# Two attention layers and two routed expert layers over 2048 tokens

A Trainium2 kernel in raw Bass, and a series of changes to it. Each change is traced through the code, then its result is given.

The kernel runs four stages on 8 samples of 256 tokens: attention A, whose weights come from a square-root, logarithm and exponential chain, a routed expert layer, attention B with rotary position tables and a row maximum, and a second expert layer. Each engine has its own program, and `meet` joins all five between phases by counting `s_phase`. In `samples_a` PE fills PSUM unit by unit, DVE clamps and forms ratios into the ring `xr`, ACT and GpSimd work in the ring `rr`, and PE multiplies each finished chunk with `vt` in `pv_a`. Counting semaphores such as `s_R`, `s_S`, `s_W` and `s_pv` order the engines chunk by chunk, and further counts guard the reuse of ring slots and PSUM banks.

## The inputs

The reference program's inputs, by name, type and shape:

~~~text
L0_attn_a_x: float32 [8, 256, 128]
L0_attn_a_Wq: float32 [128, 128]
L0_attn_a_Wk: float32 [128, 128]
L0_attn_a_Wv: float32 [128, 128]
L0_attn_a_Wo: float32 [128, 128]
L0_attn_b_qkv_w: float32 [384, 128]
L0_attn_b_qkv_b: float32 [384]
L0_attn_b_proj_w: float32 [128, 128]
L0_attn_b_proj_b: float32 [128]
L0_ffn_router_w: float32 [64, 128]
L0_ffn_e_bias: float32 [64]
L0_ffn_Wg: float32 [64, 128, 64]
L0_ffn_Wu: float32 [64, 128, 64]
L0_ffn_Wd: float32 [64, 64, 128]
L0_ffn_SWg: float32 [128, 128]
L0_ffn_SWu: float32 [128, 128]
L0_ffn_SWd: float32 [128, 128]
~~~

## The kernel

This version passes the check below. Parts that the changes do not touch are left out, as marked.

~~~python
from contextlib import ExitStack
import concourse.bass as bass
from concourse import mybir
F32 = mybir.dt.float32
F32R = mybir.dt.float32r
ALU = mybir.AluOpType
ACT = mybir.ActivationFunctionType
AX_X = mybir.AxisListType.X
P = 128
B, N = 8, 256
T = B * N
TILES = T // P
H, HD = 16, 8
E, I = 64, 64
PAIRS = E // 2
GROUPS = 4
GT = T // GROUPS
GTILES = GT // P
LT = 2 * GTILES
UNITS = H // 2
CHUNKS = H // 4
MT = N // P
UC = 2 * MT * N
VW = 32
VH = HD + 1
VB = H * VH + VW - VH + 1
R_MAX = 1e6
R_OVER = float(2 ** 20)
A_MOST = 1e12
BIG = float(2 ** 100)
FF_TOK = 512
FF_STEPS = T // FF_TOK
SCALE_B = HD ** -0.5
AHEAD = UNITS + 3
CR_GRP, CR_SCR = 2, 16
CR_WS, CR_HL, CR_H, CR_YD = 1, 2, 1, FF_STEPS
ROUTE_SCALE = 2.5
C_ID, C_HS, C_ROT, C_COS, C_SIN, C_END = 0, 128, 144, 272, 784, 1296
class Steps:
    def __init__(self, eng, sem):
        self.eng, self.sem, self.n = eng, sem, 0
    def do(self, ins):
        ins.then_inc(self.sem, 1)
        self.n += 1
    def sync(self):
        self.eng.wait_ge(self.sem, self.n)
def hybrid(nc, x, consts, wA, wB, bqk, brow, rwT, wexp, out):
    ctx = ExitStack()
    def sem(name):
        return ctx.enter_context(nc.semaphore(name))
    c_d = nc.dram_tensor("routing_coefficients", [E, T], F32, kind="Internal").ap()
    with ctx:
        def keep(name, shape, dt=F32):
            return ctx.enter_context(nc.sbuf_tensor(name, shape, dt))
        X = keep("X", [P, TILES, P])
# ... lines 56 to 67 left out
        S_QH, S_QL, S_KH, S_KL = range(4)
# ... lines 69 to 73 left out
        ps = ctx.enter_context(nc.psum_tensor("ps", [P, 8 * 512], F32))
        def bank(n, k=1):
            return ps[:, 512 * n:512 * (n + k)]
        with ExitStack() as att:
            def sb(name, shape, dt=F32):
                return att.enter_context(nc.sbuf_tensor(name, shape, dt))
# ... lines 80 to 82 left out
            with ExitStack() as att_a:
                def sa(name, shape, dt=F32):
                    return att_a.enter_context(nc.sbuf_tensor(name, shape, dt))
                gk = sa("gk", [P, CHUNKS, T], F32R)
                gq = sa("gq", [P, T], F32R)
                with ExitStack() as pre:
                    def sp_(name, shape, dt=F32):
                        return pre.enter_context(nc.sbuf_tensor(name, shape, dt))
# ... lines 91 to 98 left out
                    sqk = sp_("sqk", [P, GT])
                    qh = [sp_(f"qh{g}", [P, GT], F32R) for g in range(2)]
                    ql = [sp_(f"ql{g}", [P, GT], F32R) for g in range(2)]
                    kh = [sp_(f"kh{g}", [P, GT], F32R) for g in range(2)]
                    kl = [sp_(f"kl{g}", [P, GT], F32R) for g in range(2)]
                    tab = [sp_(f"tab{g}", [P, 2 * GTILES * H, 8], F32R) for g in range(2)]
                    tabT = [sp_(f"tabT{k}", [P, GT], F32R) for k in range(2)]
                    an = sp_("an", [P, 2 * GTILES * H])
                    an_abs = sp_("an_abs", [P, 2 * GTILES * H])
                    an_rec = sp_("an_rec", [P, 2 * GTILES * H])
                    an_cls = sp_("an_cls", [P, 2 * GTILES * H, 2])
                    an_hl = sp_("an_hl", [P, 2 * GTILES * H, 2], F32R)
                XR, RR = 4, 5
                xr = sa("xr", [P, XR, 2 * UC])
                rr = sa("rr", [P, RR, 2 * UC])
                osb = sa("osb", [P, CHUNKS, N])
                rden = sa("rden", [P, MT, H])
                otok = sa("otok", [P, MT, P])
                oT = sa("oT", [P, N])
            with ExitStack() as att_b:
                def sb_(name, shape, dt=F32):
                    return att_b.enter_context(nc.sbuf_tensor(name, shape, dt))
                q2 = [sb_(f"q2{k}", [P, CHUNKS, N], F32R) for k in range(2)]
                mx = sb_("mx", [P, CHUNKS, 4, MT])
                mtok = sb_("mtok", [P, MT, P], F32R)
                mxT = sb_("mxT", [P, N], F32R)
                mxs = sb_("mxs", [P, CHUNKS, P], F32R)
                with ExitStack() as pre_b:
                    def pb_(name, shape, dt=F32):
                        return pre_b.enter_context(nc.sbuf_tensor(name, shape, dt))
# ... lines 129 to 152 left out
        with ExitStack() as ffn:
            def sb(name, shape, dt=F32):
                return ffn.enter_context(nc.sbuf_tensor(name, shape, dt))
# ... lines 156 to 163 left out
            with ExitStack() as rtr:
                def sr(name, shape, dt=F32):
                    return rtr.enter_context(nc.sbuf_tensor(name, shape, dt))
# ... lines 167 to 188 left out
            h1 = [sb(f"h1{s}", [P, FF_TOK]) for s in range(2)]
            hf = [sb(f"hf{s}", [P, FF_TOK]) for s in range(2)]
            hh = [sb(f"hh{s}", [P, FF_TOK], F32R) for s in range(4)]
            hl = [sb(f"hl{s}", [P, FF_TOK], F32R) for s in range(4)]
            yT = sb("yT", [P, T])
        s_x = [sem(f"x_group_loaded{g}") for g in range(GROUPS)]
        s_id = sem("identity_loaded")
        s_wa = sem("a_weights_loaded")
        s_in = sem("late_inputs_loaded")
        s_bin = sem("b_inputs_loaded")
        s_out = sem("output_stored")
        s_phase = sem("phase_done")
        s_mark = sem("wait_carrier")
        s_eps = sem("eps_ready")
        s_blk = sem("blocks_ready")
        s_sel = sem("selectors_ready")
        s_wn = sem("natural_weights_ready")
        s_vone = sem("v_ones_ready")
        s_stat = sem("stats_ready")
        s_std = sem("std_ready")
        s_xn = sem("xn_ready")
        s_xnT = sem("xnT_in_psum")
        s_xT = sem("xT_ready")
        s_qk = sem("qk_in_psum")
        s_v = sem("v_in_psum")
# ... lines 214 to 294 left out
        def meet(eng, n):
            eng.sem_inc(s_phase, 1)
            eng.wait_ge(s_phase, 5 * n)
# ... lines 298 to 372 left out
        def _(pe):
# ... lines 374 to 405 left out
            def select_half(half, steps):
                for n, (table, src) in enumerate(steps):
                    for c in (2 * half, 2 * half + 1):
                        last = mm(bank(4 + c), table[rows(c), :, :].rearrange("p j r -> p (j r)"), src[rows(c), :],
                                  start=(n == 0), stop=(n == len(steps) - 1), tile_position=(32 * c, 0))
                last.then_inc((s_selL, s_selR)[half], 1)
            def select_a(g):
                pe.wait_ge(s_tab, g + 1)
                if g == 0:
                    pe.wait_ge(s_sel, 2)
                else:
                    pe.wait_ge(s_outL, 4 * g)
                for k in range(2):
                    for t in range(GTILES):
# ... lines 420 to 427 left out
                if g >= 1:
                    pe.wait_ge(s_outR, 3 * g)
                pe.wait_ge(s_tq, g + 1)
                pe.wait_ge(s_tk, g + 1)
                select_half(0, q_steps)
                select_half(1, q_steps)
                pe.wait_ge(s_outL, 4 * g + 1)
                select_half(0, k_steps)
                pe.wait_ge(s_outR, 3 * g + 1)
                select_half(1, k_steps)
                pe.wait_ge(s_outL, 4 * g + 2)
                for v in range(4):
                    if v == 2:
                        pe.wait_ge(s_outR, 3 * g + 2)
                    last = mm(bank(4 + v), gks[:, v * P:(v + 1) * P], tabT[1][:, :])
                    if v % 2 == 1:
                        last.then_inc((s_selL, s_selR)[v // 2], 1)
                pe.wait_ge(s_outL, 4 * g + 3)
                mm(bank(4), gqs[:, :], tabT[0][:, :]).then_inc(s_selL, 1)
            def prepare_a():
                project_a(0)
                norms_a(0)
                for g in range(GROUPS):
                    if g + 1 < GROUPS:
                        project_a(g + 1)
                        norms_a(g + 1)
                    select_a(g)
# ... lines 455 to 481 left out
            def pv_a(s, c):
                C = CHUNKS * s + c
                pe.wait_ge(s_W, C + 1)
                if c == 0 and s >= 1:
                    pe.wait_ge(s_ev, s)
                pv(s, c, rr[:, C % RR, :], 4).then_inc(s_pv, 1)
            def o_token_major(s):
                pe.wait_ge(s_ev, s + 1)
                if s >= 1:
                    pe.wait_ge(s_ores, s)
                for m in range(MT):
                    for c in range(CHUNKS):
# ... lines 494 to 500 left out
            def o_projected(s):
                pe.wait_ge(s_oTs, s + 1)
                for m in range(MT):
                    last = mm(bank(7)[:, m * P:(m + 1) * P], oT[:, m * P:(m + 1) * P], wa[:, 3 * P:4 * P])
                last.then_inc(s_wo, 1)
            def samples_a():
                diff(0)
                recip(0)
                for s in range(B + 2):
                    for u in range(UNITS):
                        U = s * UNITS + u
                        if U + 1 < B * UNITS:
                            diff(U + 1)
                            recip(U + 1)
                        if u % 2 == 0 and 0 <= 4 * s - 5 + u // 2 < CHUNKS * B:
                            C = 4 * s - 5 + u // 2
                            pv_a(C // CHUNKS, C % CHUNKS)
                        if 2 <= s:
                            if u == 3:
                                o_token_major(s - 2)
                            elif u == 5:
                                o_transposed(s - 2)
                            elif u == 7:
                                o_projected(s - 2)
            def rope_tables():
                pe.wait_ge(s_perm, 1)
                mm(bank(5), perm[:, 0, :], cstb[:, C_COS:C_COS + GT])
                mm(bank(6), perm[:, 0, :], cstb[:, C_SIN:C_SIN + GT])
                for r in range(2):
                    last = mm(bank(7)[:, 2 * r:2 * r + 2], perm[:, r, :], bqk_s[:, :])
                last.then_inc(s_nat, 1)
            def project_b(g):
                G = GROUPS + g
# ... lines 534 to 552 left out
            def select_b(g):
# ... lines 554 to 557 left out
                L0, R0 = 4 * GROUPS + 2 * g, 3 * GROUPS + 2 * g
                pe.wait_ge(s_outL, L0)
                select_half(0, q_steps)
                pe.wait_ge(s_outR, R0)
                select_half(1, q_steps)
                pe.wait_ge(s_outL, L0 + 1)
                select_half(0, k_steps)
                pe.wait_ge(s_outR, R0 + 1)
                select_half(1, k_steps)
            def prepare_b():
                rope_tables()
                project_b(0)
                pe.wait_ge(s_natc, 2)
                for g in range(GROUPS):
                    if g + 1 < GROUPS:
                        project_b(g + 1)
                    select_b(g)
# ... lines 575 to 607 left out
            def pv_b(s, c):
                C = CHUNKS * s + c
# ... lines 610 to 613 left out
            def samples_b():
                for U in range(AHEAD):
                    b_scores(U)
                    if U == UNITS - 1:
                        b_max_rows(0)
                for U in range(B * UNITS):
                    b_shifted(U)
                    V = U + AHEAD
                    if V < B * UNITS:
                        b_scores(V)
                        if V % UNITS == UNITS - 1:
                            b_max_rows(V // UNITS)
                    if U % 2 == 1 and U >= 3:
                        pv_b((U - 3) // UNITS, (U - 3) % UNITS // 2)
                pv_b(B - 1, CHUNKS - 1)
            def o_of_b():
                def token_major(c, half):
                    if half == 1:
                        pe.wait_ge(s_on, B + 2 * c + 1)
                    elif c >= 2:
                        pe.wait_ge(s_on, B + 2 * c - 2)
                    for r in range(8):
                        last = pe.transpose(bank(4 * (c % 2) + r // 4)[:, r % 4 * P:(r % 4 + 1) * P],
                                            o_all[:, c, :].rearrange("p (l r) -> p r l", r=16)[:, 8 * half + r, :],
                                            ident)
                    last.then_inc(s_oP, 1)
                def projected(c):
                    pe.wait_ge(s_on, B + 2 * c + 2)
                    for j in range(4):
                        last = pe.transpose(bank(4 * (c % 2) + 2)[:, j * P:(j + 1) * P], b_otok[c % 2][:, j, :], ident)
                    last.then_inc(s_oT, 1)
                    pe.wait_ge(s_oTs, B + c + 1)
                    if c >= 2:
                        pe.wait_ge(s_ores, B + c - 1)
                    for j in range(4):
                        last = mm(bank(4 * (c % 2) + 3)[:, j * P:(j + 1) * P], b_oT[c % 2][:, j * P:(j + 1) * P],
                                  wo_b[:, :])
                    last.then_inc(s_wo, 1)
                pe.wait_ge(s_bev, B)
                for c in range(CHUNKS):
                    token_major(c, 0)
                    if c >= 1:
                        projected(c - 1)
                    token_major(c, 1)
                projected(CHUNKS - 1)
# ... lines 659 to 677 left out
            def prepare_f(f):
                if f == 0:
                    pe.wait_ge(s_in, 16 * 4)
                logits(f, 0)
                coefs_transposed(f, 0)
                logits(f, 1)
                coefs_transposed(f, 1)
                pe.wait_ge(s_z, f + 1)
                for c in range(FF_STEPS):
                    if c == 3:
                        pe.wait_ge(s_ch, lap(f, 1, 0) + CR_GRP)
                    mm(bank(c), zr[:, 0:P], zr[:, :], start=True, stop=False, skip_group_check=True)
# ... lines 690 to 753 left out
        def _(act):
            st = Steps(act, s_act)
            def norm_std(stage, g):
                act.wait_ge(s_stat, GROUPS * stage + g + 1)
                act.activation(std[g][:, :], mv[g][:, :, 1], ACT.Sqrt, bias=eps_s[:, 0:1]).then_inc(s_std, 1)
            def project_a(g):
                act.wait_ge(s_xnT, g + 1)
# ... lines 761 to 764 left out
                act.activation(sqq[:, :], bank(1), ACT.Square)
                act.activation(sqk[:, :], bank(2), ACT.Square, scale=-0.5).then_inc(s_sq, 1)
                act.activation(qh[g % 2][:, :], bank(1), ACT.Copy)
                act.activation(kh[g % 2][:, :], bank(2), ACT.Copy).then_inc(s_hi, 1)
                act.wait_ge(s_v, g + 1)
                if g == 0:
                    act.wait_ge(s_vone, 1)
                act.activation(vt[:, g * GTILES:(g + 1) * GTILES, 0:H * VH]
                               .rearrange("p t (h c) -> p t h c", c=VH)[:, :, :, 0:HD],
                               bank(3).rearrange("p (t h d) -> p t h d", t=GTILES, d=HD), ACT.Copy).then_inc(s_vc, 1)
            def select_a(g):
# ... lines 776 to 778 left out
                act.wait_ge(s_selL, 4 * g + 1)
                act.activation(qt[:, 0:2, gtok(g)], left, ACT.Identity, bias=qbias[:, 0:1]).then_inc(s_outL, 1)
                act.wait_ge(s_selL, 4 * g + 2)
                act.activation(kt[:, 0:2, gtok(g)], left, ACT.Identity, bias=kbias[:, 0:1]).then_inc(s_outL, 1)
                act.wait_ge(s_selL, 4 * g + 3)
                act.activation(gk[:, 0:2, gtok(g)], left, ACT.Copy).then_inc(s_outL, 1)
                act.wait_ge(s_selL, 4 * g + 4)
                act.activation(gq[:, gtok(g)], bank(4), ACT.Copy).then_inc(s_outL, 1)
            def prepare_a():
                act.wait_ge(s_eps, 1)
                for g in range(GROUPS):
                    norm_std(0, g)
                project_a(0)
                act.wait_ge(s_blk, 1)
                for g in range(GROUPS):
                    if g + 1 < GROUPS:
                        project_a(g + 1)
                    select_a(g)
            def samples_a():
                def logs(C, scale, bias, power):
                    w = rr[:, C % RR, :]
                    act.wait_ge(s_S, C + 1)
                    if bias is None:
                        st.do(act.activation(w, w, ACT.Ln))
                    else:
                        st.do(act.activation(w, w, ACT.Ln, scale=scale, bias=bias))
                    st.sync()
                    act.activation(w, w, ACT.Exp, scale=power).then_inc(s_W, 1)
                for half in range(2 * B):
                    even, odd = 2 * half, 2 * half + 1
                    e, o = rr[:, even % RR, :], rr[:, odd % RR, :]
                    act.wait_ge(s_X, 2 * (even + 1))
                    if even >= RR:
                        act.wait_ge(s_pv, even - RR + 1)
                    act.activation(e, xr[:, even % XR, :], ACT.Sqrt, bias=one_c[:, 0:1])
                    act.activation(xr[:, even % XR, :], xr[:, even % XR, :], ACT.Sqrt).then_inc(s_R, 1)
                    act.wait_ge(s_P, half + 1)
                    act.activation(o, o, ACT.Sqrt).then_inc(s_R, 1)
                    act.preload_act_table_set("natural_log_exp_and_others")
                    if half >= 1:
                        logs(odd - 2, 2.0, one_c[:, 0:1], -1.0)
                    logs(even, 1.0, None, -2.0)
                logs(CHUNKS * B - 1, 2.0, one_c[:, 0:1], -1.0)
            def rope_tables():
                act.wait_ge(s_nat, 1)
                act.wait_ge(s_sgn, 1)
                act.activation(cos_s[:, :], bank(5), ACT.Copy)
                act.activation(sin_s[:, :], bank(6), ACT.Copy, scale=sgn[:, 0:1]).then_inc(s_natc, 1)
            def project_b(g):
                G = GROUPS + g
                act.wait_ge(s_xnT, G + 1)
                act.activation(b_xT[g % 2][:, :], bank(0), ACT.Copy).then_inc(s_xT, 1)
            def highs_b(g):
                for k, hi in enumerate((b_qh, b_kh)):
                    act.wait_ge(s_rope, 2 * g + k + 1)
                    last = act.activation(hi[g % 2][:, :], rope[k][:, :], ACT.Copy)
                last.then_inc(s_hi, 1)
            def select_b(g):
                left = bank(4, 2).rearrange("p (c n) -> p c n", c=2)
                act.wait_ge(s_selL, 4 * GROUPS + 2 * g + 1)
                act.activation(qt[:, 0:2, gtok(g)], left, ACT.Copy).then_inc(s_outL, 1)
                act.wait_ge(s_selL, 4 * GROUPS + 2 * g + 2)
                act.activation(kt[:, 0:2, gtok(g)], left, ACT.Identity, bias=kbias[:, 0:1]).then_inc(s_outL, 1)
            def prepare_b():
                for g in range(GROUPS):
                    norm_std(1, g)
                project_b(0)
                rope_tables()
                for g in range(GROUPS):
                    if g + 1 < GROUPS:
                        project_b(g + 1)
                    highs_b(g)
                    select_b(g)
            def samples_b():
                def copy_out(s):
                    act.wait_ge(s_bpv, CHUNKS * (s + 1))
                    act.activation(o_all[:, :, tok(s)], bank(6, 2).rearrange("p (c n) -> p c n", c=CHUNKS), ACT.Copy
                                   ).then_inc(s_bev, 1)
                for U in range(B * UNITS):
                    C = U // 2
                    act.wait_ge(s_s2, U + 1)
                    if C >= CHUNKS:
                        act.wait_ge(s_bpv, C - CHUNKS + 1)
                    act.activation(wr[:, C % CHUNKS, U % 2 * UC:(U % 2 + 1) * UC], bank(2 + 2 * (U % 2), 2), ACT.Exp,
                                   scale=SCALE_B).then_inc(s_e, 1)
                    if U >= UNITS and U % UNITS == 2:
                        copy_out(U // UNITS - 1)
                copy_out(B - 1)
            def o_of_b():
                for c in range(CHUNKS):
                    act.wait_ge(s_oT, B + c + 1)
                    act.activation(b_oT[c % 2][:, :], bank(4 * (c % 2) + 2), ACT.Copy).then_inc(s_oTs, 1)
            def f_norm_std(f, i):
                for g in range(2):
                    act.wait_ge(s_fstat, lap(f, i, g))
                    act.activation(std[g][:, :], mv[g][:, :, 1], ACT.Sqrt, bias=eps_s[:, 0:1]).then_inc(s_fstd, 1)
            def f_norm_copy(f, i):
                for g in range(2):
# ... lines 877 to 889 left out
            def prepare_f(f):
                f_norm_std(f, 0)
                f_norm_copy(f, 0)
                f_norm_std(f, 1)
                scores(f, 0)
                coef_copies(f, 0)
                f_norm_copy(f, 1)
                scores(f, 1)
                coef_copies(f, 1)
            def experts(f):
                s0 = (PAIRS + 1) * FF_STEPS * f
                def silu(n, c, sg_used):
                    act.wait_ge(s_g, n + 1)
                    if sg_used is not None:
                        act.wait_ge(s_h1, sg_used)
                    act.activation(sg[c % 2][:, :], bank(4 + 2 * (c % 2)), ACT.Silu).then_inc(s_sg, 1)
                def high(n, c):
                    act.wait_ge(s_h, n + CR_H)
                    act.wait_ge(s_yd, n - FF_STEPS + CR_YD)
                    act.activation(hh[c][:, :], hf[c % 2][:, :], ACT.Copy).then_inc(s_hh, 1)
                for c in range(FF_STEPS):
                    silu(s0 + c, c, s0 + c - 1 if s0 + c >= 2 else None)
                    if c >= 1:
                        high(s0 + c, c - 1)
                with act.Fori(0, PAIRS // 2) as i:
                    for s in range(2):
                        for c in range(FF_STEPS):
                            n = i * (2 * FF_STEPS) + (s0 + (s + 1) * FF_STEPS + c)
                            silu(n, c, n - 1)
                            high(n, (c - 1) % FF_STEPS)
                end = s0 + (PAIRS + 1) * FF_STEPS
                high(end, FF_STEPS - 1)
                for c in range(FF_STEPS):
                    act.wait_ge(s_yd, end - (FF_STEPS - 1 - c) + CR_YD)
                    act.activation(yT[:, c * FF_TOK:(c + 1) * FF_TOK], bank(c), ACT.Copy).then_inc(s_yT, 1)
                act.wait_ge(s_yT, FF_STEPS * (f + 1))
            act.sem_inc(s_ch, CR_GRP)
            prepare_a()
            act.wait_ge(s_outL, 4 * GROUPS)
            meet(act, 1)
            samples_a()
            act.wait_ge(s_W, CHUNKS * B)
            meet(act, 2)
            prepare_f(0)
            act.wait_ge(s_ch, GROUPS + CR_GRP)
            meet(act, 3)
            experts(0)
            meet(act, 4)
            prepare_b()
            act.wait_ge(s_outL, 6 * GROUPS)
            meet(act, 5)
            samples_b()
            o_of_b()
            act.wait_ge(s_oTs, B + CHUNKS)
            meet(act, 6)
            prepare_f(1)
            act.wait_ge(s_ch, 2 * GROUPS + CR_GRP)
            meet(act, 7)
            experts(1)
        @block.gpsimd
        def _(pool):
            def natural(w):
                return w.rearrange("p (u g d) -> p g d u", g=2, d=HD)
            def stacked(w):
                return w.rearrange("p (g d u) -> p g d u", g=2, d=HD)
            def selectors():
# ... lines 956 to 974 left out
                pool.tensor_scalar(to_k[:, :, :, 6:7], of_k[:, :, :, 5:6], R_OVER, None, ALU.mult)
                pool.tensor_scalar(to_k[:, :, :, 7:8], of_k[:, :, :, 4:5], R_OVER, None, ALU.mult).then_inc(s_sel, 1)
                pool.wait_ge(s_blk, 1)
                twice = blk[:, :, :].unsqueeze(2).broadcast_to([P, 4, 2, HD])
# ... lines 979 to 983 left out
                pool.tensor_copy(nsel[:, 0, :, 24:26], blk[:, :, 6:8])
                pool.tensor_copy(nsel[:, 1, :, 26:28], blk[:, :, 6:8]).then_inc(s_sel, 1)
            def prepare_a():
                pool.memset(one_c[:, :], 1.0)
                pool.wait_ge(s_wa, 16)
                pool.tensor_copy(natural(wn[:, 0:P]), stacked(wa[:, 0:P])).then_inc(s_wn, 1)
                pool.tensor_scalar(natural(wn[:, P:2 * P]), stacked(wa[:, P:2 * P]), -2.0, None, ALU.mult
                                   ).then_inc(s_wn, 1)
                selectors()
                pool.memset(vt[:, :, :], 1.0).then_inc(s_vone, 1)
            def samples_a():
                for C in range(CHUNKS * B):
                    pool.wait_ge(s_R, C + 1)
                    pool.tensor_tensor(rr[:, C % RR, :], xr[:, C % XR, :], rr[:, C % RR, :], ALU.add).then_inc(s_S, 1)
            def prepare_b():
                def other_half(w, e):
                    return w.rearrange("p k (h e i) -> p k h e i", e=2, i=HD // 2)[:, :, :, e, :]
                pool.wait_ge(s_bin, 16 * 4)
                pool.tensor_copy(natural(perm[:, 0, :]), stacked(ident)).then_inc(s_pool, 1)
                for k in range(2):
                    last = pool.tensor_copy(natural(w2[:, k, 0, :]), stacked(wb[:, k * P:(k + 1) * P]))
                last.then_inc(s_pool, 1)
                pool.wait_ge(s_pool, 2)
                for e in range(2):
                    last = pool.tensor_copy(other_half(perm[:, 1:2, :], e), other_half(perm[:, 0:1, :], 1 - e))
                last.then_inc(s_perm, 1)
                pool.wait_ge(s_pool, 3)
                for e in range(2):
                    last = pool.tensor_copy(other_half(w2[:, :, 1, :], e), other_half(w2[:, :, 0, :], 1 - e))
                last.then_inc(s_wn, 1)
                pool.memset(vt[:, :, :], 1.0).then_inc(s_vone, 1)
                pool.memset(mtok[:, :, :].rearrange("p t n -> p (t n)").bitcast(F32), 0.0)
                pool.memset(mxs[:, :, :].rearrange("p c n -> p (c n)").bitcast(F32), 0.0).then_inc(s_pool, 1)
                for g in range(GROUPS):
                    for k in range(2):
                        pool.wait_ge(s_u, 2 * g + k + 1)
                        if g >= 1:
                            pool.wait_ge(s_hi, GROUPS + g)
                            pool.wait_ge(s_lo, GROUPS + g)
                        pool.tensor_tensor(rope[k][:, :], u1[k][:, :], u2[k][:, :], ALU.add).then_inc(s_rope, 1)
                pool.wait_ge(s_pool, 4)
                to_m = mxs[:, :, :].rearrange("p c (j r) -> p c j r", r=32)[:, :, :, 24:26]
                of_m = ident.rearrange("p (j x) -> p j x", x=32)[:, :, 0:8].rearrange("p j (c e) -> p c j e", e=2)
                pool.tensor_copy(to_m, of_m).then_inc(s_sel, 1)
            def samples_b():
                xb = X[:, :, :]
                pool.tensor_tensor(xb, xb, pb_s[:, :].unsqueeze(1).broadcast_to([P, TILES, P]), ALU.add
                                   ).then_inc(s_pbx, 1)
            def split(slot, n, loaded):
                pool.wait_ge(s_wl[slot], loaded)
                pool.sem_inc(s_mark, 1)
                pool.tensor_copy(whi[slot][:, :], wraw[slot][:, :]).then_inc(s_whi, 1)
                pool.wait_ge(s_whi, n)
                pool.tensor_tensor(wlo[slot][:, :], wraw[slot][:, :], whi[slot][:, :],
                                   ALU.subtract).then_inc(s_ws, 1)
            def experts(f):
                w0 = (PAIRS + 1) * f
                s0 = (PAIRS + 1) * FF_STEPS * f
                loads = ((PAIRS // 2) * f, (PAIRS // 2 + 1) * f + 1)
                with pool.Fori(0, PAIRS // 2) as i:
                    for s in range(2):
                        pool.wait_ge(s_yd, i * (2 * FF_STEPS) + (s0 + s * FF_STEPS + CR_YD))
                        split(s, i * 2 + (w0 + 2 + s), i * 16 + 16 * (loads[s] + 1))
                pool.wait_ge(s_ws, w0 + PAIRS + 1 + CR_WS)
            def prepare_experts(f):
                pool.memset(zr[:, :].bitcast(F32), 0.0)
                pool.memset(one_s[:, :], 1.0).then_inc(s_z, 1)
                split(1, (PAIRS + 1) * f + 1, 16 * ((PAIRS // 2 + 1) * f + 1))
            pool.sem_inc(s_ws, CR_WS)
            prepare_a()
            pool.wait_ge(s_vone, 1)
            pool.wait_ge(s_sel, 2)
            meet(pool, 1)
            samples_a()
            pool.wait_ge(s_S, CHUNKS * B)
            meet(pool, 2)
            prepare_experts(0)
            pool.wait_ge(s_ws, 1 + CR_WS)
            meet(pool, 3)
            experts(0)
            meet(pool, 4)
            prepare_b()
            pool.wait_ge(s_vone, 2)
            pool.wait_ge(s_sel, 3)
            meet(pool, 5)
            samples_b()
            pool.wait_ge(s_pbx, 1)
            meet(pool, 6)
            prepare_experts(1)
            pool.wait_ge(s_ws, PAIRS + 2 + CR_WS)
            meet(pool, 7)
            experts(1)
        @block.vector
        def _(dve):
            st = Steps(dve, s_dve)
            def norm_stats(stage, g, done):
                for j in range(GTILES):
                    st.do(dve.bn_stats(stats[g % GROUPS][:, j, :], X[:, g * GTILES + j, :]))
                st.sync()
# ... lines 1083 to 1133 left out
            def select_a(g):
                dve.wait_ge(s_tT, g + 1)
                dve.tensor_copy(tabT[1][:, :], bank(5)).then_inc(s_tk, 1)
                right = bank(6, 2).rearrange("p (c n) -> p c n", c=2)
                dve.wait_ge(s_selR, 3 * g + 1)
                dve.tensor_scalar(qt[:, 2:4, gtok(g)], right, qbias[:, 0:1], None, ALU.add).then_inc(s_outR, 1)
                dve.wait_ge(s_selR, 3 * g + 2)
                dve.tensor_scalar(kt[:, 2:4, gtok(g)], right, kbias[:, 0:1], None, ALU.add).then_inc(s_outR, 1)
                dve.wait_ge(s_selR, 3 * g + 3)
                dve.tensor_copy(gk[:, 2:4, gtok(g)], right).then_inc(s_outR, 1)
            def prepare_a():
                dve.wait_ge(s_x[0], 16)
                norm_stats(0, 0, s_stat)
                norm_scale(0, 0)
                st.sync()
                norm_apply(0, xn[0], s_xn)
                blocks()
                for g in range(1, GROUPS):
                    dve.wait_ge(s_x[g], 16)
                    norm_stats(0, g, s_stat)
                for g in range(1, GROUPS):
                    norm_scale(0, g)
                st.sync()
                norm_apply(1, xn[1], s_xn)
                lows_a(0)
                tables_a(0)
                for g in range(GROUPS):
                    if g + 2 < GROUPS:
                        dve.wait_ge(s_xnT, g + 1)
                        norm_apply(g + 2, xn[g % 2], s_xn)
                    select_a(g)
                    if g + 1 < GROUPS:
                        lows_a(g + 1)
                        tables_a(g + 1)
            def samples_a():
                def clamp(U):
                    C = U // 2
                    dve.wait_ge(s_D, U + 1)
                    if U % 2 == 0 and C >= XR:
                        dve.wait_ge(s_S, C - XR + 1)
                    at = slice(U % 2 * UC, (U % 2 + 1) * UC)
                    dve.tensor_scalar(xr[:, C % XR, at], bank(0, 2), 0.0, None, ALU.max).then_inc(s_N, 1)
                def ratio(U):
                    C = U // 2
# ... lines 1178 to 1182 left out
                def product(C):
                    dve.wait_ge(s_X, 2 * C + 2)
                    if C >= RR:
                        dve.wait_ge(s_pv, C - RR + 1)
                    dve.scalar_tensor_tensor(rr[:, C % RR, :], xr[:, C % XR, :], 1.0, xr[:, C % XR, :],
                                             ALU.add, ALU.mult).then_inc(s_P, 1)
                def copy_out(s):
                    dve.wait_ge(s_pv, CHUNKS * (s + 1))
                    if s >= 1:
                        dve.wait_ge(s_oP, s)
                    dve.tensor_copy(osb[:, :, :], bank(4, 2).rearrange("p (c n) -> p c n", c=CHUNKS)).then_inc(s_ev, 1)
# ... lines 1194 to 1203 left out
                def transposed(s):
                    dve.wait_ge(s_oT, s + 1)
                    if s >= 1:
                        dve.wait_ge(s_wo, s)
                    dve.tensor_copy(oT[:, :], bank(6)[:, 0:N]).then_inc(s_oTs, 1)
                def residual(s):
                    dve.wait_ge(s_wo, s + 1)
                    xg = X[:, MT * s:MT * (s + 1), :]
                    dve.tensor_tensor(xg, xg, bank(7)[:, 0:N].rearrange("p (m d) -> p m d", d=P), ALU.add
                                      ).then_inc(s_ores, 1)
                for s in range(B + 2):
                    for u in range(UNITS):
                        U = s * UNITS + u
                        if s < B:
                            clamp(U)
                        if u == 0 and s >= 3:
                            residual(s - 3)
                        if u == 1 and s >= 2:
                            copy_out(s - 2)
                        if u == 4 and s >= 2:
                            normalise(s - 2)
                        if u == 6 and s >= 2:
                            transposed(s - 2)
                        if s < B:
                            ratio(U)
                            if u % 4 == 3:
                                product(U // 2)
                residual(B - 1)
            def prepare_b():
                def rope_parts(g):
                    for k in range(2):
                        dve.wait_ge((s_p1, s_p2)[k], g + 1)
                        if g >= 1:
                            dve.wait_ge(s_rope, 2 * (g - 1) + k + 1)
                        dve.scalar_tensor_tensor(u1[k][:, :], bank(1 + 2 * k), b2[:, 0, k:k + 1], cos_s[:, :],
                                                 ALU.add, ALU.mult)
                        dve.scalar_tensor_tensor(u2[k][:, :], bank((2, 0)[k]), b2[:, 1, k:k + 1], sin_s[:, :],
                                                 ALU.add, ALU.mult).then_inc(s_u, 1)
                def v_biased(g):
                    dve.wait_ge(s_v, GROUPS + g + 1)
                    if g == 0:
                        dve.wait_ge(s_vone, 2)
                    dve.tensor_tensor(vt[:, g * GTILES:(g + 1) * GTILES, 0:H * VH]
                                      .rearrange("p t (h c) -> p t h c", c=VH)[:, :, :, 0:HD],
# ... lines 1248 to 1255 left out
                def select_b(g):
                    right = bank(6, 2).rearrange("p (c n) -> p c n", c=2)
                    dve.wait_ge(s_selR, 3 * GROUPS + 2 * g + 1)
                    dve.tensor_copy(qt[:, 2:4, gtok(g)], right).then_inc(s_outR, 1)
                    dve.wait_ge(s_selR, 3 * GROUPS + 2 * g + 2)
                    dve.tensor_scalar(kt[:, 2:4, gtok(g)], right, kbias[:, 0:1], None, ALU.add).then_inc(s_outR, 1)
                for g in range(GROUPS):
                    norm_stats(1, g, s_stat)
# ... lines 1264 to 1291 left out
            def samples_b():
# ... lines 1293 to 1297 left out
                def max_rows(s):
# ... lines 1299 to 1315 left out
                    dve.tensor_tensor(q2[s % 2][:, :, :], bank(0, 2).rearrange("p (c n) -> p c n", c=CHUNKS),
                                      qt[:, :, tok(s)], ALU.add).then_inc(s_q2, 1)
                dve.wait_ge(s_sel, 3)
                for U in range(B * UNITS):
                    head_max(U)
                    if U % UNITS == UNITS - 1:
                        max_rows(U // UNITS)
            def o_of_b():
                def normalise(c, half):
                    n = 2 * c + half
                    dve.wait_ge(s_oP, B + n + 1)
                    raw = bank(4 * (c % 2), 2).rearrange("p (r j x) -> p r j x", r=8, x=32)
                    den = b_rden[c % 2][:, 8 * half:8 * half + 8, :]
                    st.do(dve.reciprocal(den, raw[:, :, :, HD]))
                    st.sync()
                    if c >= 2:
                        dve.wait_ge(s_oT, B + c - 1)
                    dve.tensor_tensor(b_otok[c % 2][:, :, :].rearrange("p j (r d) -> p r j d", d=HD)
                                      [:, 8 * half:8 * half + 8, :, :], raw[:, :, :, 0:HD],
                                      den.unsqueeze(3).broadcast_to([P, 8, 4, HD]), ALU.mult).then_inc(s_on, 1)
                def residual(c):
                    dve.wait_ge(s_wo, B + c + 1)
                    xg = X[:, 4 * c:4 * (c + 1), :]
                    dve.tensor_tensor(xg, xg, bank(4 * (c % 2) + 3).rearrange("p (t d) -> p t d", d=P), ALU.add
                                      ).then_inc(s_ores, 1)
                dve.wait_ge(s_pbx, 1)
                for c in range(CHUNKS):
                    normalise(c, 0)
                    if c >= 1:
                        residual(c - 1)
                    normalise(c, 1)
                residual(CHUNKS - 1)
# ... lines 1348 to 1409 left out
            def prepare_f(f):
                marks()
                if f == 0:
                    dve.wait_ge(s_ores, B)
                else:
                    dve.wait_ge(s_ores, B + CHUNKS)
                f_norm(f, 0)
                f_norm_apply(f, 0)
                lows(f, 0)
                f_norm(f, 1)
                route(f, 0)
                f_norm_apply(f, 1)
                lows(f, 1)
                route(f, 1)
# ... lines 1424 to 1453 left out
                end = s0 + (PAIRS + 1) * FF_STEPS
                low(end, FF_STEPS - 1)
                for c in range(FF_STEPS):
                    dve.wait_ge(s_yP, FF_STEPS * f + c + 1)
                    xg = X[:, c * GTILES:(c + 1) * GTILES, :]
                    dve.tensor_tensor(xg, xg, bank(4 + c).rearrange("p (t d) -> p t d", d=P),
                                      ALU.add).then_inc(s_res, 1)
                dve.wait_ge(s_res, FF_STEPS * (f + 1))
            dve.sem_inc(s_hl, CR_HL)
            dve.sem_inc(s_h, CR_H)
            dve.memset(eps_s[:, :], 1e-5).then_inc(s_eps, 1)
            prepare_a()
            dve.wait_ge(s_outR, 3 * GROUPS)
            meet(dve, 1)
            samples_a()
            dve.wait_ge(s_ores, B)
            meet(dve, 2)
            prepare_f(0)
            meet(dve, 3)
            experts(0)
            meet(dve, 4)
            prepare_b()
            dve.wait_ge(s_outR, 5 * GROUPS)
            meet(dve, 5)
            samples_b()
            o_of_b()
            dve.wait_ge(s_ores, B + CHUNKS)
            meet(dve, 6)
            prepare_f(1)
            meet(dve, 7)
            experts(1)
_OUTS = [((8, 256, 128), "float32")]
def _feature_order():
    import numpy as np
    g, d, u = (a.ravel() for a in np.meshgrid(np.arange(2), np.arange(HD), np.arange(UNITS), indexing="ij"))
    head = 2 * u + g
    return head * HD + d, head, d
def _constants():
    import numpy as np
# ... lines 1493 to 1526 left out
def kernel(**inputs):
# ... lines 1528 to 1533 left out
    for name, a in _layout(inputs).items():
        a = _np.ascontiguousarray(a)
        arrays[f"in_{name}_dram"] = a
        args.append(nc.dram_tensor(f"in_{name}_dram", a.shape, _mybir.dt.from_np(a.dtype), kind="ExternalInput").ap())
    for i, (shape, dtype) in enumerate(_OUTS):
        dt = _mybir.dt.from_np(_np.dtype(dtype))
        args.append(nc.dram_tensor(f"out_{i}_dram", shape, dt, kind="ExternalOutput").ap())
# ... lines 1541 to 1544 left out
~~~

## The check

Each version is built for the chip and then run in the instruction-level simulator with its race detector on. The run must end, and the outputs must be finite and agree with the reference within bounds. A version can fail by a data race (a PSUM bank conflict among them), a semaphore race, a deadlock, NaN or inf, wrong values, a read of memory that it has not written, or a refusal by the build. The simulator fills memory that was never written with NaN and refuses most reads of bytes that still belong to an earlier tile.

## Change 1, to the kernel above

~~~diff
--- before.py
+++ after.py
@@ -815,10 +815,14 @@
                     act.wait_ge(s_P, half + 1)
                     act.activation(o, o, ACT.Sqrt).then_inc(s_R, 1)
                     act.preload_act_table_set("natural_log_exp_and_others")
-                    if half >= 1:
-                        logs(odd - 2, 2.0, one_c[:, 0:1], -1.0)
-                    logs(even, 1.0, None, -2.0)
-                logs(CHUNKS * B - 1, 2.0, one_c[:, 0:1], -1.0)
+                    act.wait_ge(s_S, even + 1)
+                    st.do(act.activation(e, e, ACT.Ln))
+                    act.wait_ge(s_S, odd + 1)
+                    st.do(act.activation(o, o, ACT.Ln, scale=2.0, bias=one_c[:, 0:1]))
+                    act.wait_ge(s_act, st.n - 1)
+                    act.activation(e, e, ACT.Exp, scale=-2.0).then_inc(s_W, 1)
+                    st.sync()
+                    act.activation(o, o, ACT.Exp, scale=-1.0).then_inc(s_W, 1)
             def rope_tables():
                 act.wait_ge(s_nat, 1)
                 act.wait_ge(s_sgn, 1)
~~~

The change makes ACT's `samples_a` take the Ln and Exp of the even and odd chunks together in each half, instead of leaving the odd chunk to the next half. Two things are to be checked: whether `s_S` can reach `odd + 1` while ACT stands at that wait, and whether the wait for `st.n - 1` on `s_act` means that the Ln of `e` is complete before its Exp.

In half h the new wait asks `s_S` for `odd + 1`, which is 2h + 2. Ahead of it on ACT stand the in-place `ACT.Sqrt` of `xr` and `act.activation(o, o, ACT.Sqrt)`, which bring `s_R` to 2h + 2. GpSimd's add for chunk `C` waits only for `C + 1` on `s_R`, so the odd add needs no later ACT instruction, and `s_S` reaches 2h + 2. A half now leaves `s_W` at 2h + 2, where the kernel above left 2h + 1, so the `pv_a` counts awaited by `product` and by ACT come no later in ACT's order.

Each half adds two `st.do` steps, the Ln of `e` first and the Ln of `o` second. The Trainium skill's PSUM page says that ScalarE's queue is strict FIFO and that an increment attached to an engine instruction fires on its completion. A count of `st.n - 1` can therefore lack only the Ln of `o`, and the Exp of `e` reads finished values. `st.sync()` does the same for `o`.

Verdict: it passes the check.

Result: the version passed the check.

## Change 2, to the kernel above

~~~diff
--- before.py
+++ after.py
@@ -1031,7 +1031,6 @@
                                    ).then_inc(s_pbx, 1)
             def split(slot, n, loaded):
                 pool.wait_ge(s_wl[slot], loaded)
-                pool.sem_inc(s_mark, 1)
                 pool.tensor_copy(whi[slot][:, :], wraw[slot][:, :]).then_inc(s_whi, 1)
                 pool.wait_ge(s_whi, n)
                 pool.tensor_tensor(wlo[slot][:, :], wraw[slot][:, :], whi[slot][:, :],
@@ -1051,11 +1050,8 @@
                 split(1, (PAIRS + 1) * f + 1, 16 * ((PAIRS // 2 + 1) * f + 1))
             pool.sem_inc(s_ws, CR_WS)
             prepare_a()
-            pool.wait_ge(s_vone, 1)
-            pool.wait_ge(s_sel, 2)
             meet(pool, 1)
             samples_a()
-            pool.wait_ge(s_S, CHUNKS * B)
             meet(pool, 2)
             prepare_experts(0)
             pool.wait_ge(s_ws, 1 + CR_WS)
@@ -1063,11 +1059,8 @@
             experts(0)
             meet(pool, 4)
             prepare_b()
-            pool.wait_ge(s_vone, 2)
-            pool.wait_ge(s_sel, 3)
             meet(pool, 5)
             samples_b()
-            pool.wait_ge(s_pbx, 1)
             meet(pool, 6)
             prepare_experts(1)
             pool.wait_ge(s_ws, PAIRS + 2 + CR_WS)
~~~

The change removes the `s_mark` increment from GpSimd's `split` and six of GpSimd's waits on its own semaphores before `meet`. Two things are to be checked: whether another engine's wait covers the GpSimd work counted by `s_vone`, `s_sel`, `s_S` and `s_pbx` before its buffers are used or reused, and whether `tensor_copy` in `split` is still held by both `s_yd` and `s_wl[slot]`.

The `vt` memsets count in `s_vone`: ACT's `project_a(0)` waits for 1 before writing `vt`, and DVE's `v_biased(0)` waits for 2. PE's `select_a(0)` has `pe.wait_ge(s_sel, 2)`, and DVE's `samples_b` has `dve.wait_ge(s_sel, 3)`. The last GpSimd add brings `s_S` to 32; the last `logs` call waits for 32, and ACT then waits for 32 on `s_W` before `meet(act, 2)`. No engine passes that `meet` until all five have counted in `s_phase`, so the adds are over before `xr` and `rr` are reused. DVE's `o_of_b` has `dve.wait_ge(s_pbx, 1)` before any `residual` touches `X`.

In GpSimd's `experts` the wait on `s_yd` comes first, then `pool.wait_ge(s_wl[slot], loaded)`, then the `tensor_copy`, all in one program order. The removed increment held nothing back. ACT's `high` already puts two loop-dependent waits, on `s_h` and `s_yd`, directly before one activation inside a `Fori`, so this form builds, and both waits still precede the write of `whi[slot]`.

Verdict: it passes the check.

Result: the version passed the check.

## Change 3, on top of change 1

~~~diff
--- before.py
+++ after.py
@@ -108,7 +108,7 @@
                     an_rec = sp_("an_rec", [P, 2 * GTILES * H])
                     an_cls = sp_("an_cls", [P, 2 * GTILES * H, 2])
                     an_hl = sp_("an_hl", [P, 2 * GTILES * H, 2], F32R)
-                XR, RR = 4, 5
+                XR, RR = 4, 4
                 xr = sa("xr", [P, XR, 2 * UC])
                 rr = sa("rr", [P, RR, 2 * UC])
                 osb = sa("osb", [P, CHUNKS, N])
@@ -1228,6 +1228,8 @@
                             normalise(s - 2)
                         if u == 6 and s >= 2:
                             transposed(s - 2)
+                        if u == 7 and 1 <= s <= B:
+                            copy_out(s - 1)
                         if s < B:
                             ratio(U)
                             if u % 4 == 3:
~~~

The change cuts the `rr` ring from five slots to four and adds a call of `copy_out(s - 1)` at `u == 7` in the Vector engine's `samples_a`. Two things are to be checked: whether `pv_a` can bring `s_pv` to the counts that `product` and `copy_out` await where they stand, and whether each sample is copied to `osb` and counted in `s_ev` exactly once.

PE issues `pv_a` at even `u` with `C = 4 * s - 5 + u // 2`, so chunk C stands at unit 2C + 10, behind `diff` of unit 2C + 11. Chunk 0 comes at unit 10 and chunk 1 at unit 12, behind `diff(13)`. DVE calls `product(5)` at `s` = 1, `u` = 3, which is unit 11. With `RR` at 4 it waits for 5 - 4 + 1 = 2 on `s_pv`.

Every `clamp` reads the single pair `bank(0, 2)`, so PE can fill it for unit 13 only after `clamp(12)`. On DVE `clamp(12)` stands behind `product(5)`. The circle closes: `product(5)` sees `s_pv` at 1 and needs chunk 1, chunk 1 needs `diff(13)`, `diff(13)` needs `clamp(12)`, and `clamp(12)` needs `product(5)`. ACT in half 2 stays at its `s_P` wait.

The added `copy_out(s - 1)` covers samples 0 to 7, and the kept `copy_out(s - 2)` covers them again, so `s_ev` would count 16. That second fault first stands at unit 15, after the stop at unit 11.

Verdict: it deadlocks.

Result: the version deadlocked.

~~~text
DeadlockException: Deadlock detected!
simulate(): machine quiescent with 59 timeline(s) still parked — deadlock:
  core 0 I-3574: parked on SemWait { wait: SyncWait { sync_type: semaphore, id: 140, ant_name: Some("ratio_product_ready"), wait_mode: sem_ge_imm, wait_value: Some(3), wait_reg: None }, receive_overhead_ns: 8 }
  core 0 I-3575: parked on DeviceAcquire { device: Engine { engine: Activation, component: WAIT_STAGE }, role: OTHER, parts: DeviceParts { mask: 65535, mode: 0 } }
  core 0 I-3577: parked on DeviceAcquire { device: Engine { engine: Activation, component: WAIT_STAGE }, role: OTHER, parts: DeviceParts { mask: 65535, mode: 0 } }
  core 0 I-3579: parked on DeviceAcquire { device: Engine { engine: Activation, component: WAIT_STAGE }, role: OTHER, parts: DeviceParts { mask: 65535, mode: 0 } }
[cut]
~~~

## Change 4, on top of change 2

~~~diff
--- before.py
+++ after.py
@@ -108,7 +108,7 @@
                     an_rec = sp_("an_rec", [P, 2 * GTILES * H])
                     an_cls = sp_("an_cls", [P, 2 * GTILES * H, 2])
                     an_hl = sp_("an_hl", [P, 2 * GTILES * H, 2], F32R)
-                XR, RR = 4, 5
+                XR, RR = 4, 4
                 xr = sa("xr", [P, XR, 2 * UC])
                 rr = sa("rr", [P, RR, 2 * UC])
                 osb = sa("osb", [P, CHUNKS, N])
@@ -198,7 +198,6 @@
         s_bin = sem("b_inputs_loaded")
         s_out = sem("output_stored")
         s_phase = sem("phase_done")
-        s_mark = sem("wait_carrier")
         s_eps = sem("eps_ready")
         s_blk = sem("blocks_ready")
         s_sel = sem("selectors_ready")
@@ -512,11 +511,13 @@
                         if U + 1 < B * UNITS:
                             diff(U + 1)
                             recip(U + 1)
-                        if u % 2 == 0 and 0 <= 4 * s - 5 + u // 2 < CHUNKS * B:
-                            C = 4 * s - 5 + u // 2
-                            pv_a(C // CHUNKS, C % CHUNKS)
+                        if 1 <= s <= B:
+                            if u in (0, 1):
+                                pv_a(s - 1, u)
+                            elif u in (4, 5):
+                                pv_a(s - 1, u - 2)
                         if 2 <= s:
-                            if u == 3:
+                            if u == 2:
                                 o_token_major(s - 2)
                             elif u == 5:
                                 o_transposed(s - 2)
@@ -1211,12 +1212,12 @@
                             clamp(U)
                         if u == 0 and s >= 3:
                             residual(s - 3)
-                        if u == 1 and s >= 2:
-                            copy_out(s - 2)
-                        if u == 4 and s >= 2:
+                        if u == 3 and s >= 2:
                             normalise(s - 2)
                         if u == 6 and s >= 2:
                             transposed(s - 2)
+                        if u == 7 and 1 <= s <= B:
+                            copy_out(s - 1)
                         if s < B:
                             ratio(U)
                             if u % 4 == 3:
@@ -1456,21 +1457,17 @@
             dve.sem_inc(s_h, CR_H)
             dve.memset(eps_s[:, :], 1e-5).then_inc(s_eps, 1)
             prepare_a()
-            dve.wait_ge(s_outR, 3 * GROUPS)
             meet(dve, 1)
             samples_a()
-            dve.wait_ge(s_ores, B)
             meet(dve, 2)
             prepare_f(0)
             meet(dve, 3)
             experts(0)
             meet(dve, 4)
             prepare_b()
-            dve.wait_ge(s_outR, 5 * GROUPS)
             meet(dve, 5)
             samples_b()
             o_of_b()
-            dve.wait_ge(s_ores, B + CHUNKS)
             meet(dve, 6)
             prepare_f(1)
             meet(dve, 7)
~~~

The change cuts `rr` to four slots, moves `pv_a`, `o_token_major`, `copy_out` and `normalise` within the sample, and removes `s_mark` and four Vector waits before `meet`. Two things are to be checked: whether every `s_pv` and `s_ev` wait can be met in the new order, and whether the Vector work counted by `s_outR` and `s_ores` is ordered before what later phases do with its buffers.

For loop `s`, `pv_a` issues chunks 4s - 4 to 4s - 1 at units 8s, 8s + 1, 8s + 4 and 8s + 5. `product(4s + 1)` at unit 8s + 3 needs chunk 4s - 3, and `product(4s + 3)` at 8s + 7 needs chunk 4s - 1. PE reaches these behind `diff` of 8s + 2 and 8s + 6, whose preceding clamps stand before those products on DVE. ACT's half h - 1 leaves `s_W` at 2h - 1, and `product(2h + 1)` needs 2h - 2. `copy_out(s - 1)` at 8s + 7 follows all four chunks and serves `pv_a(s, 0)` at 8s + 8.

The twelfth `s_outR` count ends `select_a(3)`. `product(1)`, later on DVE's strict FIFO queue, leads through `s_P` and `s_W` to chunk 0's `pv_a`, before PE reads samples 6 and 7 or refills banks 6 and 7 for the output. In phase B, `q2` is written behind `select_b(3)` on that queue, and `s_q2` counts it for PE's shifted scores. `prepare_f` itself waits on `s_ores` for `B` and `B + CHUNKS` before `f_norm`.

Verdict: it passes the check.

Result: the version passed the check.

## Change 5, on top of change 4

~~~diff
--- before.py
+++ after.py
@@ -796,15 +796,6 @@
                         project_a(g + 1)
                     select_a(g)
             def samples_a():
-                def logs(C, scale, bias, power):
-                    w = rr[:, C % RR, :]
-                    act.wait_ge(s_S, C + 1)
-                    if bias is None:
-                        st.do(act.activation(w, w, ACT.Ln))
-                    else:
-                        st.do(act.activation(w, w, ACT.Ln, scale=scale, bias=bias))
-                    st.sync()
-                    act.activation(w, w, ACT.Exp, scale=power).then_inc(s_W, 1)
                 for half in range(2 * B):
                     even, odd = 2 * half, 2 * half + 1
                     e, o = rr[:, even % RR, :], rr[:, odd % RR, :]
@@ -816,10 +807,14 @@
                     act.wait_ge(s_P, half + 1)
                     act.activation(o, o, ACT.Sqrt).then_inc(s_R, 1)
                     act.preload_act_table_set("natural_log_exp_and_others")
-                    if half >= 1:
-                        logs(odd - 2, 2.0, one_c[:, 0:1], -1.0)
-                    logs(even, 1.0, None, -2.0)
-                logs(CHUNKS * B - 1, 2.0, one_c[:, 0:1], -1.0)
+                    act.wait_ge(s_S, even + 1)
+                    st.do(act.activation(e, e, ACT.Ln))
+                    act.wait_ge(s_S, odd + 1)
+                    st.do(act.activation(o, o, ACT.Ln, scale=2.0, bias=one_c[:, 0:1]))
+                    act.wait_ge(s_act, st.n - 1)
+                    act.activation(e, e, ACT.Exp, scale=-2.0).then_inc(s_W, 1)
+                    st.sync()
+                    act.activation(o, o, ACT.Exp, scale=-1.0).then_inc(s_W, 1)
             def rope_tables():
                 act.wait_ge(s_nat, 1)
                 act.wait_ge(s_sgn, 1)
@@ -926,10 +921,8 @@
                 act.wait_ge(s_yT, FF_STEPS * (f + 1))
             act.sem_inc(s_ch, CR_GRP)
             prepare_a()
-            act.wait_ge(s_outL, 4 * GROUPS)
             meet(act, 1)
             samples_a()
-            act.wait_ge(s_W, CHUNKS * B)
             meet(act, 2)
             prepare_f(0)
             act.wait_ge(s_ch, GROUPS + CR_GRP)
@@ -937,11 +930,9 @@
             experts(0)
             meet(act, 4)
             prepare_b()
-            act.wait_ge(s_outL, 6 * GROUPS)
             meet(act, 5)
             samples_b()
             o_of_b()
-            act.wait_ge(s_oTs, B + CHUNKS)
             meet(act, 6)
             prepare_f(1)
             act.wait_ge(s_ch, 2 * GROUPS + CR_GRP)
~~~

The change pairs the even and odd Ln and Exp in ACT's `samples_a` and removes ACT's waits on `s_outL`, `s_W` and `s_oTs` before four `meet` calls. Two things are to be checked: whether the paired order keeps every `s_S` and `s_pv` wait reachable with four `rr` slots, and whether ACT's last writes of `gq` and `kt` are complete before `samples_a` and `samples_b` read them.

In half h both `s_R` increments precede the wait for `odd + 1`, so GpSimd can raise `s_S` to 2h + 2. Half h - 1 leaves `s_W` at 2h, while the four-slot waits need only chunks 2h - 4 and 2h - 3, so the paired order can proceed. The last `gq` copy reads bank 4, and `pv_a(0, 0)` refills that bank only after `s_W` counts a later ACT Exp. Samples 6 and 7, which use that `gq` group, come later still.

In `select_b(3)` ACT's last step reads banks 4 and 5 into `kt` and makes `s_outL` 24. PE's waits there end at `L0 + 1` = 23. `meet` starts with `eng.sem_inc(s_phase, 1)`; the Trainium skill's PSUM page says that such a sequencer increment waits for dispatch of earlier instructions, not completion.

In `samples_b`, unit 1 uses `bank(2 + 2 * (U % 2), 2)`, banks 4 and 5. ACT's Exp for it waits for `b_shifted(1)`, so no earlier Exp of that pair holds PE back. PE writes bank 4 there unordered against ACT's read of it into `kt`, a PSUM collision.

Verdict: it fails with a data race.

Result: the version failed with a data race.

~~~text
PsumBankConflict: PSUM bank conflict (core 0): PE WRITE(ps) and the earlier Activation READ(ps) both use PSUM bank 4, partitions 0-31, and nothing orders them: the earlier instruction is Activation instruction #474 and engine PE is only synchronized with Activation instructions through #473. Two engines may not access one 2048-byte PSUM bank within the same 32-partition quadrant at the same time, reads included and whether or not their bytes overlap (here partitions 0-127 on Activation and 0-127 on PE): the bank is one single-ported RAM per partition and the hardware does not arbitrate. On trn2 the NEFF runs to completion and NRT reports TRAINIUM_NC_ERROR_TYPE_PSUM_COLLISION (NRT_EXEC_COMPLETED_WITH_ERR, code 1004), a colliding read can return corrupted data and a colliding Activation or DVE write is mostly dropped; measured for every pairing of a PE write, an Activation read or write and a DVE read or write in one block, clean across quadrants and across banks. Order the two with a semaphore wait, or put them on different banks. (neuron-cc's scheduler fences such pairs, in a pass concourse does not run; Tile serializes the accesses to each PSUM bank.)
[cut]
~~~

## Change 6, on top of change 4

~~~diff
--- before.py
+++ after.py
@@ -796,15 +796,6 @@
                         project_a(g + 1)
                     select_a(g)
             def samples_a():
-                def logs(C, scale, bias, power):
-                    w = rr[:, C % RR, :]
-                    act.wait_ge(s_S, C + 1)
-                    if bias is None:
-                        st.do(act.activation(w, w, ACT.Ln))
-                    else:
-                        st.do(act.activation(w, w, ACT.Ln, scale=scale, bias=bias))
-                    st.sync()
-                    act.activation(w, w, ACT.Exp, scale=power).then_inc(s_W, 1)
                 for half in range(2 * B):
                     even, odd = 2 * half, 2 * half + 1
                     e, o = rr[:, even % RR, :], rr[:, odd % RR, :]
@@ -816,10 +807,14 @@
                     act.wait_ge(s_P, half + 1)
                     act.activation(o, o, ACT.Sqrt).then_inc(s_R, 1)
                     act.preload_act_table_set("natural_log_exp_and_others")
-                    if half >= 1:
-                        logs(odd - 2, 2.0, one_c[:, 0:1], -1.0)
-                    logs(even, 1.0, None, -2.0)
-                logs(CHUNKS * B - 1, 2.0, one_c[:, 0:1], -1.0)
+                    act.wait_ge(s_S, even + 1)
+                    st.do(act.activation(e, e, ACT.Ln))
+                    act.wait_ge(s_S, odd + 1)
+                    st.do(act.activation(o, o, ACT.Ln, scale=2.0, bias=one_c[:, 0:1]))
+                    act.wait_ge(s_act, st.n - 1)
+                    act.activation(e, e, ACT.Exp, scale=-2.0).then_inc(s_W, 1)
+                    st.sync()
+                    act.activation(o, o, ACT.Exp, scale=-1.0).then_inc(s_W, 1)
             def rope_tables():
                 act.wait_ge(s_nat, 1)
                 act.wait_ge(s_sgn, 1)
@@ -926,10 +921,8 @@
                 act.wait_ge(s_yT, FF_STEPS * (f + 1))
             act.sem_inc(s_ch, CR_GRP)
             prepare_a()
-            act.wait_ge(s_outL, 4 * GROUPS)
             meet(act, 1)
             samples_a()
-            act.wait_ge(s_W, CHUNKS * B)
             meet(act, 2)
             prepare_f(0)
             act.wait_ge(s_ch, GROUPS + CR_GRP)
@@ -941,7 +934,6 @@
             meet(act, 5)
             samples_b()
             o_of_b()
-            act.wait_ge(s_oTs, B + CHUNKS)
             meet(act, 6)
             prepare_f(1)
             act.wait_ge(s_ch, 2 * GROUPS + CR_GRP)
~~~

The change pairs the even and odd Ln and Exp in ACT's `samples_a` and removes three ACT waits before `meet`, keeping the one for `6 * GROUPS` on `s_outL`. Two things are to be checked: whether ACT's last `gq` write in `select_a` is complete before `samples_a` reads it, and whether other engines' waits cover the ACT work counted by `s_W` and `s_oTs` before its buffers are reused.

ACT's last step in `select_a(3)` reads `bank(4)` into `gq[:, gtok(g)]` and makes `s_outL` 16, while PE's waits there end at 15, which covers groups 0 to 2. Group 3 is tokens 1536 to 2047, samples 6 and 7, whose units start at 48. At unit 8, PE's `pv_a(0, 0)` waits for 1 on `s_W`. That count comes from an Exp behind the `gq` copy on ACT's queue, which the Trainium skill's PSUM page calls strict FIFO. It orders both the refill of bank 4 and the later reads of group 3. The paired Ln waits are met, since both `s_R` increments of a half precede them.

The last Exp makes `s_W` 32. `pv_a(7, 3)` waits for 32, `copy_out(7)` for 32 on `s_pv`, and DVE's `residual(B - 1)` for 8 on `s_wo`, all before DVE's second `meet`, so `rr` is free. The last `b_oT` copy makes `s_oTs` 12; PE's `projected(3)` waits for 12, and DVE's `residual(3)` waits for its `s_wo` before `meet(dve, 6)`.

Verdict: it passes the check.

Result: the version passed the check.
